# A change to a kernel

A Trainium2 kernel in Tile for eight cores. Each change is traced through the code before it is run; then its result is given, and at the end why.

## The inputs

From the reference program:

~~~python
kernel_name = 'mk_adaln_ffn_d1_seqx_r4_5d9366'
~~~

The reference program's inputs, by name, type and shape, before any split over the cores:

~~~text
x: bfloat16 [8, 256, 256]
cond_256: bfloat16 [8, 64]
L0_cond_q_right: bfloat16 [4, 64]
L0_cond_spectral_gate: bfloat16 [1, 1, 1, 64]
L0_ffn_router_w: bfloat16 [256, 8]
L0_ffn_router_b: bfloat16 [8]
L0_ffn_w1: bfloat16 [8, 256, 2048]
L0_ffn_b1: bfloat16 [8, 2048]
L0_ffn_w2: bfloat16 [8, 1024, 256]
L0_ffn_b2: bfloat16 [8, 256]
~~~

## The kernel

This version passes the check below.

~~~python
import ml_dtypes
import numpy as np
import concourse.bass as bass
import concourse.tile as tile
from concourse import mybir
BF = mybir.dt.bfloat16
F16 = mybir.dt.float16
F32 = mybir.dt.float32
I32 = mybir.dt.int32
ALU = mybir.AluOpType
ACTF = mybir.ActivationFunctionType
AX = mybir.AxisListType
CAPS = (32, 64)
SERVED = 32
GROUPS = [list(range(8))]
CORES = ("core_a", "core_b", "hbm")
def input_shard_spec():
    return {
        "x": (CORES, None, None),
    }
def _quaternion_table():
    left = [[(0, 1), (1, -1), (2, -1), (3, -1)],
            [(1, 1), (0, 1), (3, -1), (2, 1)],
            [(2, 1), (3, 1), (0, 1), (1, -1)],
            [(3, 1), (2, -1), (1, 1), (0, 1)]]
    right = [[(0, 1), (1, -1), (2, -1), (3, -1)],
             [(1, 1), (0, 1), (3, 1), (2, -1)],
             [(2, 1), (3, -1), (0, 1), (1, 1)],
             [(3, 1), (2, 1), (1, -1), (0, 1)]]
    conj = [1, -1, -1, -1]
    t = np.zeros((13, 2, 37), np.float32)
    for jj in range(2):
        for i in range(4):
            for a in range(4):
                q, s = left[i][a]
                t[q, jj, i * 4 + a] = s
        for jt in range(2):
            for a in range(4):
                q, s = right[a][2 * jt + jj]
                t[8 + q, jj, 16 + jt * 4 + a] = s * conj[q]
        t[12, jj, 24] = 1
        for r in range(8):
            t[r, jj, 25 + r] = 1
        for r in range(4):
            t[8 + r, jj, 33 + r] = 1
    return t.reshape(13, 74).astype(ml_dtypes.bfloat16)
def _serve_overflow(tc, ins, sb, ps, xr, oh, pos, over, rev, ones, ident, res):
    nc = tc.nc
    w1, b1, w2, b2 = (ins["L0_ffn_" + n] for n in ("w1", "b1", "w2", "b2"))
    w1v = w1.rearrange("e (k p) f -> p e k f", p=128)
    n_ = SERVED
    loose = dict(channel_multiplier=0, allow_small_or_imprecise_dtypes=True)
    lim = sb.tile([128, 2, 8], F32, name="o_lim")
    for t in range(2):
        nc.gpsimd.iota(lim[:, t, :], [[256, 8]], base=CAPS[t], **loose)
    slot = sb.tile([128, n_], F32, name="o_slot")
    nc.gpsimd.iota(slot[:], [[1, n_]], base=0, **loose)
    steps = sb.tile([1, 8, 8], F32, name="o_steps")
    nc.gpsimd.iota(steps[:], [[0, 8], [n_, 8]], base=0, **loose)
    base = sb.tile([1, 8], F32, name="o_base")
    nc.gpsimd.iota(base[:], [[256, 8]], base=CAPS[0], **loose)
    for t in range(2):
        nc.vector.scalar_tensor_tensor(lim[:, t, :], lim[:, t, :], pos[:, t:t + 1], oh[:, t, :],
                                       op0=ALU.is_le, op1=ALU.mult)
    beyond = sb.tile([128, 2], F32, name="o_beyond")
    nc.vector.reduce_max(beyond[:], lim[:], axis=AX.X)
    posx = sb.tile([128, 2], F32, name="o_posx")
    nc.vector.scalar_tensor_tensor(posx[:], pos[:], 1.0, beyond[:], op0=ALU.add, op1=ALU.mult)
    nc.vector.tensor_scalar_add(posx[:], posx[:], -1.0)
    ov = sb.tile([1, 8], F32, name="o_ov")
    nc.vector.tensor_tensor(ov[:], over[:, 0, :], over[:, 1, :], op=ALU.max)
    rem = sb.tile([1, 8], F32, name="o_rem")
    nc.vector.tensor_scalar_add(rem[:], over[:, 1, :], float(CAPS[1] - CAPS[0]))
    nc.vector.scalar_tensor_tensor(rem[:], ov[:], 0.0, rem[:], op0=ALU.is_gt, op1=ALU.mult)
    nc.vector.tensor_tensor(steps[:], rem[:].unsqueeze(2).to_broadcast([1, 8, 8]), steps[:], op=ALU.is_gt)
    n_steps = sb.tile([1, 1], F32, name="o_n")
    nc.vector.reduce_sum(n_steps[:], steps[:].rearrange("p e i -> p (e i)"), axis=AX.X)
    n_int = sb.tile([1, 1], I32, name="o_ni")
    nc.vector.tensor_copy(n_int[:], n_steps[:])
    top = sb.tile([1, 1], F32, name="o_top")
    hit = sb.tile([1, 8], F32, name="o_hit")
    mine = sb.tile([1, 8], F32, name="o_mine")
    eid = sb.tile([1, 1], I32, name="o_eid")
    off = sb.tile([1, 8], F32, name="o_off8")
    offb = sb.tile([1, 1], BF, name="o_offb")
    offs = sb.tile([128, 1], F32, name="o_off")
    posd = sb.tile([128, 2], F32, name="o_posd")
    go = sb.tile([128, 2, n_], BF, name="o_g")
    got = sb.tile([n_, 2, 128], BF, name="o_gt")
    xg = sb.tile([128, 2, n_], BF, name="o_xg")
    a1 = [sb.tile([128, 2, 512], BF, name=f"o_w1{i}") for i in range(4)]
    a2 = sb.tile([128, 8, 256], BF, name="o_w2")
    c1 = sb.tile([16, 128], BF, name="o_b1r")
    c2 = sb.tile([1, 256], BF, name="o_b2r")
    bias = sb.tile([128, 16], F32, name="o_b1")
    sig = sb.tile([128, 8, n_], BF, name="o_sg")
    h = sb.tile([128, 8, n_], BF, name="o_h")
    ysb = sb.tile([n_, 256], BF, name="o_y")
    count = nc.values_load(n_int[0:1, 0:1], min_val=0, max_val=64)
    with tc.For_i(0, count) as _:
        nc.vector.reduce_max(top[:], rem[:], axis=AX.X)
        nc.vector.scalar_tensor_tensor(hit[:], rem[:], top[:], rev[0:1, 0, :], op0=ALU.is_ge, op1=ALU.mult)
        nc.vector.reduce_max(top[:], hit[:], axis=AX.X)
        nc.vector.tensor_scalar(eid[:], top[:], -1.0, 8.0, op0=ALU.mult, op1=ALU.add)
        nc.vector.tensor_scalar(mine[:], rev[0:1, 0, :], top[:], None, op0=ALU.is_equal)
        nc.vector.tensor_tensor(off[:], mine[:], base[:], op=ALU.mult)
        nc.vector.reduce_max(offb[:], off[:], axis=AX.X)
        nc.vector.scalar_tensor_tensor(rem[:], mine[:], float(-n_), rem[:], op0=ALU.mult, op1=ALU.add)
        nc.vector.scalar_tensor_tensor(base[:], mine[:], float(n_), base[:], op0=ALU.mult, op1=ALU.add)
        e = nc.values_load(eid[0:1, 0:1], engines=[mybir.EngineType.SP], min_val=0, max_val=7)
        for q in range(2):
            for i in (1, 0):
                f0 = i * 1024 + q * 512
                nc.sync.dma_start(a1[2 * q + i][:], w1v[:, bass.ds(e, 1), :, f0:f0 + 512])
            if q == 0:
                nc.sync.dma_start(c1[:], b1[bass.ds(e, 1), :].rearrange("o (j p) -> (o j) p", p=128))
                nc.sync.dma_start(c2[:], b2[bass.ds(e, 1), :])
        nc.sync.dma_start(a2[:], w2[bass.ds(e, 1), :, :].rearrange("o (j p) d -> p (o j) d", p=128))
        op_ = ps.tile([128, 1], F32, tag="b", name="o_op")
        nc.tensor.matmul(op_[:], ones[0:1, 0:128], offb[:], start=True, stop=True)
        nc.vector.tensor_copy(offs[:], op_[:])
        nc.vector.tensor_scalar(posd[:], posx[:], offs[:], None, op0=ALU.subtract)
        for t in range(2):
            nc.vector.tensor_scalar(go[:, t, :], slot[:], posd[:, t:t + 1], None, op0=ALU.is_equal)
        xp = ps.tile([128, 2, n_], F32, tag="b", name="o_xp")
        for d in range(2):
            for t in range(2):
                nc.tensor.matmul(xp[:, d, :], xr[:, t, d * 128:(d + 1) * 128], go[:, t, :],
                                 start=(d == 0 and t == 0), stop=(d == 1 and t == 1))
        nc.vector.tensor_copy(xg[:], xp[:])
        gp = ps.tile([n_, 2, 128], BF, tag="b", name="o_gp")
        for t in range(2):
            nc.tensor.transpose(gp[:, t, :], go[:, t, :], ident[:])
        nc.scalar.copy(got[:], gp[:])
        bp = ps.tile([128, 16], F32, tag="b", name="o_bp")
        nc.tensor.matmul(bp[:], c1[:], ident[0:16, 0:16], start=True, stop=True)
        nc.vector.tensor_copy(bias[:], bp[:])
        for q in range(2):
            hp = ps.tile([128, 4, 2, n_], F32, tag="b", name="o_hp")
            for j in range(4):
                for i in (1, 0):
                    for d in range(2):
                        nc.tensor.matmul(hp[:, j, i, :], a1[2 * q + i][:, d, j * 128:(j + 1) * 128],
                                         xg[:, d, :], start=(j == 0 and i == 1 and d == 0),
                                         stop=(j == 3 and i == 0 and d == 1))
            for j in range(4):
                k = 4 * q + j
                nc.scalar.activation(sig[:, k, :], hp[:, j, 1, :], ACTF.Sigmoid, bias=bias[:, 8 + k:9 + k])
            for j in range(4):
                k = 4 * q + j
                nc.vector.scalar_tensor_tensor(h[:, k, :], hp[:, j, 0, :], bias[:, k:k + 1], sig[:, k, :],
                                               op0=ALU.add, op1=ALU.mult)
        yp = ps.tile([n_, 256], F32, tag="b", name="o_yp")
        nc.tensor.matmul(yp[:], ones[0:1, 0:n_], c2[:], start=True, stop=False)
        for j in range(8):
            nc.tensor.matmul(yp[:], h[:, j, :], a2[:, j, :], start=False, stop=(j == 7))
        nc.scalar.copy(ysb[:], yp[:])
        rp = ps.tile([128, 2, 256], F32, tag="b", name="o_rp")
        for t in range(2):
            nc.tensor.matmul(rp[:, t, :], got[:, t, :], ysb[:], start=(t == 0), stop=(t == 1))
        nc.vector.tensor_tensor(res[:], rp[:], res[:], op=ALU.add)
def kernel(tc, ins, outs):
    nc = tc.nc
    ins = {k: v[tuple(slice(None) for _ in v.shape)] for k, v in ins.items()}
    x, out = ins["x"], outs[0][:, :, :]
    cond, qr, spectral = ins["cond_256"], ins["L0_cond_q_right"], ins["L0_cond_spectral_gate"]
    rw, rb = ins["L0_ffn_router_w"], ins["L0_ffn_router_b"]
    w1, b1, w2, b2 = (ins["L0_ffn_" + n] for n in ("w1", "b1", "w2", "b2"))
    pid = nc.sync.partition_id()
    table = nc.inline_tensor(_quaternion_table(), name="quat_table")
    with (
        tc.sbuf_pool(name="sb", bufs=1) as sb,
        tc.sbuf_pool(name="hp", bufs=6) as hp,
        tc.psum_pool(name="ps", bufs=4) as ps,
        tc.psum_pool(name="psy", bufs=1) as psy,
        tc.manual_schedule(),
    ):
        gs = sb.tile([13, 64], BF, name="gs")
        nc.gpsimd.dma_start(gs[12:13, :], spectral.rearrange("a b c d -> (a b c) d"))
        rwt = sb.tile([64, 4, 8], BF, name="rwt")
        rwv = rw.rearrange("(i c) e -> c i e", c=64)
        nc.gpsimd.dma_start(rwt[:], rwv)
        st = sb.tile([13, 2, 37], BF, name="st")
        nc.scalar.dma_start(st[:], table[:, :].rearrange("r (j c) -> r j c", j=2))
        nc.sync.dma_start(gs[0:8, :], cond[:, :])
        nc.sync.dma_start(gs[8:12, :], qr[:, :])
        xn = sb.tile([128, 2, 256], BF, name="xn")
        nc.scalar.dma_start(xn[:], x[0].rearrange("(p two) d -> p two d", two=2))
        rbt = sb.tile([1, 8], BF, name="rbt")
        nc.scalar.dma_start(rbt[:], rb.unsqueeze(0))
        nc.scalar.preload_act_table(ACTF.Sigmoid)
        w1t = sb.tile([128, 2, 2048], BF, name="w1t")
        w1v = w1.rearrange("e (k p) f -> p e k f", p=128)
        for k in range(2):
            nc.sync.dma_start(w1t[:, k, :], w1v[:, bass.ds(pid, 1), k, :])
        b1r = sb.tile([16, 128], BF, name="b1r")
        nc.sync.dma_start(b1r[:], b1[bass.ds(pid, 1), :].rearrange("o (j p) -> (o j) p", p=128))
        b2r = sb.tile([1, 256], BF, name="b2r")
        nc.sync.dma_start(b2r[:], b2[bass.ds(pid, 1), :])
        w2t = sb.tile([128, 8, 256], BF, name="w2t")
        nc.sync.dma_start(w2t[:], w2[bass.ds(pid, 1), :, :].rearrange("o (j p) d -> p (o j) d", p=128))
        ident = sb.tile([128, 128], BF, name="ident")
        nc.gpsimd.memset(ident[:], 1.0)
        nc.gpsimd.affine_select(
            out=ident[:], in_=ident[:], compare_op=ALU.is_equal, fill=0.0, base=0,
            pattern=[[1, 128]], channel_multiplier=-1,
        )
        tri = sb.tile([128, 128], BF, name="tri")
        nc.gpsimd.memset(tri[:], 1.0)
        nc.gpsimd.affine_select(
            out=tri[:], in_=tri[:], compare_op=ALU.is_gt, fill=0.0, base=0,
            pattern=[[1, 128]], channel_multiplier=-1,
        )
        rev = sb.tile([128, 2, 8], F32, name="rev")
        nc.gpsimd.iota(rev[:], [[0, 2], [-1, 8]], base=8, channel_multiplier=0,
                       allow_small_or_imprecise_dtypes=True)
        erow = sb.tile([1, 2, 8], BF, name="erow")
        nc.gpsimd.iota(erow[:], [[0, 2], [256, 8]], base=0, channel_multiplier=0,
                       allow_small_or_imprecise_dtypes=True)
        wtab = sb.tile([128, 512], F16, name="wtab")
        nc.gpsimd.iota(wtab[:], [[16, 4], [256, 8], [1, 16]], base=0, channel_multiplier=0,
                       allow_small_or_imprecise_dtypes=True)
        res = sb.tile([128, 2, 256], F32, name="res")
        ones = sb.tile([128, 512], BF, name="ones")
        nc.vector.memset(ones[:], 1.0)
        caps = sb.tile([1, 2, 8], F32, name="caps")
        nc.vector.memset(caps[:, 0, :], float(CAPS[0]))
        nc.vector.memset(caps[:, 1, :], float(CAPS[1]))
        half = sb.tile([128, 2], F32, name="half")
        nc.vector.memset(half[:], -0.5)
        bits = sb.tile([128, 2, 8], F32, name="bits")
        for e in range(8):
            nc.vector.memset(bits[:, :, e:e + 1], float(2 ** (7 - e)))
        i2 = sb.tile([128, 64], BF, name="i2")
        nc.vector.tensor_add(i2[:], ident[:, 0:64], ident[:, 64:128])
        yb = [psy.tile([128, 512], F32, name=f"yb{i}") for i in range(4)]
        def keep_warm(n, cols=512):
            for _ in range(n):
                nc.tensor.matmul(yb[3][:, 0:cols], ones[:, 0:128], ones[:, 0:cols], start=True, stop=True)
        keep_warm(4)
        keep_warm(1, 256)
        qp = ps.tile([128, 37], F32, tag="b", name="qp")
        nc.tensor.matmul(qp[0:64, :], gs[:], st[:, 0, :], start=True, stop=True)
        nc.tensor.matmul(qp[64:128, :], gs[:], st[:, 1, :], start=True, stop=True)
        keep_warm(1)
        rwp = ps.tile([128, 4, 8], F32, tag="b", name="rwp")
        for p in (0, 64):
            nc.tensor.matmul(rwp[p:p + 64], ident[0:64, 0:64], rwt[:], start=True, stop=True)
        keep_warm(1, 256)
        xt = sb.tile([128, 2, 2, 128], BF, name="xt")
        xtp = ps.tile([128, 2, 2, 128], BF, tag="b", name="xtp")
        for t in range(2):
            for d in range(2):
                nc.tensor.transpose(xtp[:, t, d, :], xn[:, t, d * 128:(d + 1) * 128], ident[:])
        q = sb.tile([128, 37], F32, name="q")
        nc.vector.tensor_copy(q[:], qp[:])
        sq = sb.tile([128, 12], F32, name="sq")
        nrm = sb.tile([128, 2], F32, name="nrm")
        for i, (a, b) in enumerate(((25, 33), (33, 37))):
            nc.vector.tensor_tensor_reduce(sq[:, a - 25:b - 25], q[:, a:b], q[:, a:b], 1.0, 1e-8,
                                           ALU.mult, ALU.add, nrm[:, i:i + 1])
        rs = sb.tile([128, 2], F32, name="rs")
        nc.gpsimd.tensor_tensor(rs[:], nrm[:], half[:], op=ALU.pow)
        pm = sb.tile([128, 2, 4, 4], F32, name="pm")
        nc.vector.tensor_tensor(
            pm[:],
            q[:, 0:16].rearrange("p (i a) -> p i a", i=4).unsqueeze(1).to_broadcast([128, 2, 4, 4]),
            q[:, 16:24].rearrange("p (t a) -> p t a", t=2).unsqueeze(2).to_broadcast([128, 2, 4, 4]),
            op=ALU.mult,
        )
        rwg = sb.tile([128, 4, 8], F32, name="rwg")
        nc.vector.tensor_scalar(rwg[:], rwp[:], q[:, 24:25], None, op0=ALU.mult)
        m = sb.tile([128, 2, 4], F32, name="m")
        nc.vector.reduce_sum(m[:], pm[:], axis=AX.X)
        rot = sb.tile([128, 8, 64], BF, name="rot")
        mf = m[:].rearrange("p t i -> p (t i)")
        nc.gpsimd.tensor_tensor(
            rot[:], mf.unsqueeze(2).to_broadcast([128, 8, 64]),
            i2[:].unsqueeze(1).to_broadcast([128, 8, 64]), op=ALU.mult)
        for t in range(2):
            nc.scalar.copy(xt[:, t], xtp[:, t])
        wp = sb.tile([128, 2, 8, 4], F32, name="wp")
        nc.vector.tensor_tensor(
            wp[:],
            rwg[:].rearrange("p i e -> p e i").unsqueeze(1).to_broadcast([128, 2, 8, 4]),
            m[:].unsqueeze(2).to_broadcast([128, 2, 8, 4]),
            op=ALU.mult,
        )
        wr = sb.tile([128, 2, 8], F32, name="wr")
        nc.vector.reduce_sum(wr[:], wp[:], axis=AX.X)
        scg = sb.tile([128, 2], F32, name="scg")
        nc.vector.tensor_scalar(scg[:, 1:2], rs[:, 0:1], rs[:, 1:2], q[:, 24:25], op0=ALU.mult, op1=ALU.mult)
        wrh = sb.tile([128, 2, 2, 8], BF, name="wrh")
        nc.vector.tensor_scalar(wrh[:, 0], wr[:], rs[:, 0:1], rs[:, 1:2], op0=ALU.mult, op1=ALU.mult)
        nc.vector.tensor_tensor(scg[:, 0:1], rs[:, 0:1], rs[:, 1:2], op=ALU.mult)
        xts = sb.tile([128, 2, 2, 128], BF, name="xts")
        for t in range(2):
            nc.scalar.activation(xts[:, t], xtp[:, t], ACTF.Copy, scale=scg[:, 1:2])
        nc.vector.scalar_tensor_tensor(wrh[:, 1], wr[:], scg[:, 0:1], wrh[:, 0], op0=ALU.mult,
                                       op1=ALU.subtract)
        rotv = rot[:].rearrange("p (t i) c -> p t (i c)", t=2)
        lg = ps.tile([128, 2, 8], F32, tag="b", name="lg")
        nc.tensor.matmul(lg[:, 0, :], ones[0:1, 0:128], rbt[:], start=True, stop=False)
        nc.tensor.matmul(lg[:, 1, :], ones[0:1, 0:128], rbt[:], start=False, stop=False)
        keep_warm(1, 384)
        for h in range(2):
            for t in range(2):
                for d in range(2):
                    nc.tensor.matmul(lg[:, t, :], xt[:, t, d, :], wrh[:, h, d, :],
                                     start=False, stop=(t == 1 and d == 1 and h == 1))
        rk = ps.tile([128, 2, 8], F32, tag="b", name="rk")
        nc.tensor.matmul(rk[:].rearrange("p t e -> p (t e)"), ones[0:1, 0:128],
                         erow[:].rearrange("p t e -> p (t e)"), start=True, stop=False)
        xr = sb.tile([128, 2, 256], BF, name="xr")
        for t in range(2):
            xrp = ps.tile([128, 256], F32, tag="b", name="xrp")
            for d in range(2):
                nc.tensor.matmul(xrp[:], xts[:, t, d, :], rotv[:, d, :], start=(d == 0), stop=(d == 1))
            nc.scalar.copy(xr[:, t, :], xrp[:])
        keep_warm(1)
        mx = sb.tile([128, 2], F32, name="mx")
        nc.vector.reduce_max(mx[:], lg[:], axis=AX.X)
        hit = sb.tile([128, 2, 8], F32, name="hit")
        hits = sb.tile([128, 2], F32, name="hits")
        for t in range(2):
            nc.vector.scalar_tensor_tensor(hit[:, t, :], lg[:, t, :], mx[:, t:t + 1], bits[:, t, :],
                                           op0=ALU.is_ge, op1=ALU.mult, accum_out=hits[:, t:t + 1])
        oh = sb.tile([128, 2, 8], BF, name="oh")
        nc.vector.scalar_tensor_tensor(oh[:], hit[:], 2.0, hits[:].unsqueeze(2).to_broadcast([128, 2, 8]),
                                       op0=ALU.mult, op1=ALU.is_gt)
        nc.tensor.matmul(rk[:].rearrange("p t e -> p (t e)"), tri[:],
                         oh[:].rearrange("p t e -> p (t e)"), start=False, stop=False)
        nc.tensor.matmul(rk[:, 1, :], ones[:, 0:128], oh[:, 0, :], start=False, stop=True)
        cnt = ps.tile([128, 2, 8], F32, tag="b", name="cnt")
        for c, t in ((0, 0), (1, 0), (1, 1)):
            nc.tensor.matmul(cnt[:, c, :], ones[:, 0:128], oh[:, t, :], start=(c == 0), stop=(t == 1))
        keep_warm(2)
        sel = sb.tile([128, 2, 8], F32, name="sel")
        pos = sb.tile([128, 2], F32, name="pos")
        for t in range(2):
            nc.vector.tensor_tensor_reduce(sel[:, t, :], rk[:, t, :], oh[:, t, :], 1.0, 0.0,
                                           ALU.mult, ALU.add, pos[:, t:t + 1])
        g = sb.tile([128, 2, 512], BF, name="g")
        for t, c0, c1 in ((0, 0, 256), (1, 0, 256), (1, 256, 512)):
            nc.vector.tensor_scalar(g[:, t, c0:c1], wtab[:, c0:c1], pos[:, t:t + 1], None,
                                    op0=ALU.is_equal)
        over = sb.tile([1, 2, 8], F32, name="over")
        nc.vector.tensor_tensor(over[:], cnt[0:1], caps[:], op=ALU.subtract)
        flag = sb.tile([1, 1], I32, name="flag")
        nc.vector.reduce_max(flag[:], over[:].rearrange("p t e -> p (t e)"), axis=AX.X)
        nc.gpsimd.tensor_copy(res[:], xn[:])
        xs = [sb.tile([128, 8, w], BF, name=f"xs{w}") for w in (64, 66)]
        xin = [sb.tile([128, 8, w], BF, name=f"xin{w}") for w in (64, 66)]
        nc.scalar.copy(xs[1][:, :, 64:66], cnt[:, 1, :].unsqueeze(2).to_broadcast([128, 8, 2]))
        yi = [sb.tile([128, 2, 256], BF, name=f"yi{i}") for i in range(2)]
        ys = [sb.tile([128, 2, 256], BF, name=f"ys{i}") for i in range(2)]
        ob = [sb.tile([128, 256], BF, name=f"ob{t}") for t in range(2)]
        every = [sb.tile([128, 8, 256], BF, name=f"every{t}") for t in range(2)]
        with tc.collective(
            replica_groups=GROUPS,
            shared_outs=[a[:] for a in (*xin, *yi, *every)], sems=9,
        ) as cc:
            def dispatch(ph):
                inc = cc.remote_dma_broadcast_einops(
                    xin[ph][:], xs[ph][:], remote_sem=cc.sems[ph], rearrange="R p S f -> S p R f")
                cc.wait_inc(cc.sems[ph], inc, acquire=[xin[ph][:]])
            xgp = [ps.tile([128, 256], F32, tag="b", name="xgp") for d in range(2)]
            for t in range(2):
                for d in range(2):
                    nc.tensor.matmul(xgp[d][:], xr[:, t, d * 128:(d + 1) * 128], g[:, t, 0:256],
                                     start=(t == 0), stop=(t == 1))
            for d in range(2):
                nc.tensor.matmul(yb[d][:, 0:256], xr[:, 1, d * 128:(d + 1) * 128], g[:, 1, 256:512],
                                 start=True, stop=True)
            for ph in range(2):
                for d in range(2):
                    dst = xs[ph][:, :, d * 32:(d + 1) * 32].rearrange("p e (n r) -> p n e r", n=2)
                    src = (yb if ph else xgp)[d][:, 0:256].rearrange("p (n e r) -> p n e r", n=2, e=8)
                    if d == 1:
                        nc.scalar.copy(dst, src)
                    else:
                        nc.vector.tensor_copy(dst, src)
                dispatch(ph)
            overflow = nc.values_load(flag[0:1, 0:1], min_val=-64, max_val=256)
            with tc.If(overflow > 0):
                _serve_overflow(tc, ins, sb, ps, xr, oh, pos, over, rev, ones, ident, res)
            b1p = ps.tile([128, 16], F32, tag="b", name="b1p")
            nc.tensor.matmul(b1p[:], b1r[:], ident[0:16, 0:16], start=True, stop=True)
            b1c = sb.tile([128, 16], F32, name="b1c")
            nc.vector.tensor_copy(b1c[:], b1p[:])
            gt = sb.tile([128, 4, 2, 128], BF, name="gt")
            def transpose_g(t):
                gtp = ps.tile([128, 4, 128], BF, tag="b", name="gtp")
                for n in range(2 + 2 * t):
                    nc.tensor.transpose(gtp[:, n, :], g[:, t, n * 128:(n + 1) * 128], ident[:])
                nc.scalar.copy(gt[:, 0:2 + 2 * t, t, :], gtp[:, 0:2 + 2 * t, :])
            def init_y(ph):
                for n in range(2):
                    nc.tensor.matmul(yb[2 * ph + n][:, 0:256], ones[0:1, 0:128], b2r[:],
                                     start=True, stop=False)
            init_y(0)
            transpose_g(0)
            transpose_g(1)
            hb = [ps.tile([128, 2, 32, 8], F32, tag="b", name=f"hb{i}") for i in range(4)]
            hs = {}
            wide = sb.tile([1, 2], F32, name="wide")
            width = sb.tile([1, 1], I32, name="width")
            shapes = [nc.tensor.shape_register(i) for i in range(2)]
            def measure():
                nc.vector.reduce_max(wide[:, 0:1], xin[1][0:1, :, 64], axis=AX.X)
                nc.vector.tensor_scalar(wide[:, 1:2], wide[:, 0:1], -32.0, 1.0, op0=ALU.add, op1=ALU.max)
                nc.vector.tensor_scalar(width[:], wide[:, 1:2], 32.0, None, op0=ALU.min)
            def set_width():
                w = nc.values_load(width[0:1, 0:1], engines=[mybir.EngineType.PE], min_val=1, max_val=32)
                nc.tensor.move_shape(shapes, [[(1, w), (66, 8)], [(8, w), (1, 8)]])
            def ffn1(ph, j):
                hp_ = hb[j % 4]
                for i, ag in enumerate((1, 0)):
                    for d in range(2):
                        w = w1t[:, d, ag * 1024 + j * 128: ag * 1024 + (j + 1) * 128]
                        src, dst = xin[ph][:, :, d * 32:(d + 1) * 32].rearrange("p k r -> p r k"), hp_[:, i]
                        if ph == 1:
                            src, dst = src.shape_from_register(shapes[0]), dst.shape_from_register(shapes[1])
                        nc.tensor.matmul(dst, w, src, start=(i == 0 and d == 0), stop=(i == 1 and d == 1))
            def gate(ph, j):
                sig = hp.tile([128, 32, 8], BF, tag="sg", name="sg")
                nc.scalar.activation(sig[:], hb[j % 4][:, 0], ACTF.Sigmoid, bias=b1c[:, 8 + j:9 + j])
                return sig
            def apply(ph, j, sig):
                h = hp.tile([128, 32, 8], BF, tag="h", name="h")
                nc.vector.scalar_tensor_tensor(h[:], hb[j % 4][:, 1], b1c[:, j:j + 1], sig[:],
                                               op0=ALU.add, op1=ALU.mult)
                hs[ph, j] = h
            def glu(ph, j):
                apply(ph, j, gate(ph, j))
            def ffn2(ph, j):
                h = hs.pop((ph, j))
                for n in range(2):
                    nc.tensor.matmul(yb[2 * ph + n][:, 0:256], h[:, n * 16:(n + 1) * 16, :], w2t[:, j, :],
                                     start=False, stop=(j == 7))
            def give_back(ph):
                nc.vector.tensor_copy(ys[ph][:, 0, :], yb[2 * ph][:, 0:256])
                nc.scalar.copy(ys[ph][:, 1, :], yb[2 * ph + 1][:, 0:256])
                inc = cc.remote_dma_broadcast_einops(
                    yi[ph][:], ys[ph][:], remote_sem=cc.sems[2 + ph],
                    rearrange="R (r S) n d -> S (R r) n d")
                cc.wait_inc(cc.sems[2 + ph], inc, acquire=[yi[ph][:]])
            ov = out.rearrange("b (p t) d -> t p b d", t=2)
            ops = []
            def combine(t, n0, n1):
                if n0 == 0:
                    ops.append(yb[t][:, 256:512])
                for n in range(n0, n1):
                    nc.tensor.matmul(ops[t], gt[:, n, t, :], yi[n // 2][:, n % 2, :],
                                     start=(n == 0), stop=(n == 1 + 2 * t))
            sent = {}
            def finish(t, pieces):
                nc.vector.tensor_tensor(ob[t][:], ops[t], res[:, t, :], op=ALU.add)
                for k in range(pieces):
                    part = slice(k * 128 // pieces, (k + 1) * 128 // pieces)
                    sem = cc.sems[4 + t + k]
                    inc = cc.remote_dma_broadcast_einops(
                        every[t][part], ob[t][part], remote_sem=sem, repeat="R p f -> S p R f")
                    sent.setdefault(t, []).append((sem, inc, part))
            def store(t, p0, p1, queue):
                queue.dma_start(ov[t][p0:p1], every[t][p0:p1])
            def arrive(t, queues=()):
                for i, (sem, inc, part) in enumerate(sent[t]):
                    cc.wait_inc(sem, inc, acquire=[every[t][part]])
                    if queues:
                        store(t, part.start, part.stop, queues[i])
            for j in range(8):
                ffn1(0, j)
                glu(0, j)
                if j == 2:
                    init_y(1)
                    measure()
                if j == 6:
                    set_width()
                if j >= 2:
                    ffn2(0, j - 2)
            ffn1(1, 0)
            glu(1, 0)
            ffn2(0, 6)
            ffn1(1, 1)
            sig = gate(1, 1)
            ffn2(0, 7)
            give_back(0)
            apply(1, 1, sig)
            ffn1(1, 2)
            glu(1, 2)
            ffn2(1, 0)
            ffn1(1, 3)
            glu(1, 3)
            ffn2(1, 1)
            ffn1(1, 4)
            glu(1, 4)
            ffn2(1, 2)
            combine(0, 0, 2)
            finish(0, 1)
            ffn1(1, 5)
            glu(1, 5)
            ffn1(1, 6)
            glu(1, 6)
            ffn1(1, 7)
            glu(1, 7)
            for j in range(3, 7):
                ffn2(1, j)
            combine(1, 0, 2)
            ffn2(1, 7)
            give_back(1)
            arrive(0)
            store(0, 0, 64, nc.scalar)
            for _ in range(10):
                nc.tensor.matmul(hb[0][:, 0].rearrange("p r k -> p (r k)"), ones[:, 0:128], ones[:, 0:256],
                                 start=True, stop=True)
            combine(1, 2, 4)
            finish(1, 4)
            store(0, 64, 128, nc.gpsimd)
            arrive(1, (nc.sync, nc.scalar, nc.sync, nc.scalar))
~~~

## The check

Each version is built for the chip and then run in the instruction-level simulator with its race detector on. The run must end, and the outputs must be finite and agree with the reference within bounds. A version can fail by a data race, a semaphore race, a deadlock, NaN or inf, wrong values, a read of memory that it has not written, or a refusal by the build. The simulator fills memory that was never written with NaN and refuses most reads of bytes that still belong to an earlier tile. Tile gives a tile its slot at its first write; tiles of one tag take their slots in the order in which the code first writes them, while other ready work may be reordered; a deadlock over slots is found when the kernel is built.

## Change 1, to the kernel above

~~~diff
--- before.py
+++ after.py
@@ -170,7 +170,7 @@
     table = nc.inline_tensor(_quaternion_table(), name="quat_table")
     with (
         tc.sbuf_pool(name="sb", bufs=1) as sb,
-        tc.sbuf_pool(name="hp", bufs=6) as hp,
+        tc.sbuf_pool(name="hp", bufs=7) as hp,
         tc.psum_pool(name="ps", bufs=4) as ps,
         tc.psum_pool(name="psy", bufs=1) as psy,
         tc.manual_schedule(),
@@ -242,11 +242,10 @@
         qp = ps.tile([128, 37], F32, tag="b", name="qp")
         nc.tensor.matmul(qp[0:64, :], gs[:], st[:, 0, :], start=True, stop=True)
         nc.tensor.matmul(qp[64:128, :], gs[:], st[:, 1, :], start=True, stop=True)
-        keep_warm(1)
+        keep_warm(1, 320)
         rwp = ps.tile([128, 4, 8], F32, tag="b", name="rwp")
         for p in (0, 64):
             nc.tensor.matmul(rwp[p:p + 64], ident[0:64, 0:64], rwt[:], start=True, stop=True)
-        keep_warm(1, 256)
         xt = sb.tile([128, 2, 2, 128], BF, name="xt")
         xtp = ps.tile([128, 2, 2, 128], BF, tag="b", name="xtp")
         for t in range(2):
@@ -286,13 +285,13 @@
             m[:].unsqueeze(2).to_broadcast([128, 2, 8, 4]),
             op=ALU.mult,
         )
+        scg = sb.tile([128, 2], F32, name="scg")
+        nc.vector.tensor_tensor(scg[:, 0:1], rs[:, 0:1], rs[:, 1:2], op=ALU.mult)
         wr = sb.tile([128, 2, 8], F32, name="wr")
         nc.vector.reduce_sum(wr[:], wp[:], axis=AX.X)
-        scg = sb.tile([128, 2], F32, name="scg")
-        nc.vector.tensor_scalar(scg[:, 1:2], rs[:, 0:1], rs[:, 1:2], q[:, 24:25], op0=ALU.mult, op1=ALU.mult)
+        nc.vector.tensor_tensor(scg[:, 1:2], scg[:, 0:1], q[:, 24:25], op=ALU.mult)
         wrh = sb.tile([128, 2, 2, 8], BF, name="wrh")
-        nc.vector.tensor_scalar(wrh[:, 0], wr[:], rs[:, 0:1], rs[:, 1:2], op0=ALU.mult, op1=ALU.mult)
-        nc.vector.tensor_tensor(scg[:, 0:1], rs[:, 0:1], rs[:, 1:2], op=ALU.mult)
+        nc.vector.tensor_scalar(wrh[:, 0], wr[:], scg[:, 0:1], None, op0=ALU.mult)
         xts = sb.tile([128, 2, 2, 128], BF, name="xts")
         for t in range(2):
             nc.scalar.activation(xts[:, t], xtp[:, t], ACTF.Copy, scale=scg[:, 1:2])
@@ -302,7 +301,7 @@
         lg = ps.tile([128, 2, 8], F32, tag="b", name="lg")
         nc.tensor.matmul(lg[:, 0, :], ones[0:1, 0:128], rbt[:], start=True, stop=False)
         nc.tensor.matmul(lg[:, 1, :], ones[0:1, 0:128], rbt[:], start=False, stop=False)
-        keep_warm(1, 384)
+        keep_warm(1)
         for h in range(2):
             for t in range(2):
                 for d in range(2):
@@ -381,26 +380,25 @@
                     else:
                         nc.vector.tensor_copy(dst, src)
                 dispatch(ph)
-            overflow = nc.values_load(flag[0:1, 0:1], min_val=-64, max_val=256)
-            with tc.If(overflow > 0):
-                _serve_overflow(tc, ins, sb, ps, xr, oh, pos, over, rev, ones, ident, res)
             b1p = ps.tile([128, 16], F32, tag="b", name="b1p")
             nc.tensor.matmul(b1p[:], b1r[:], ident[0:16, 0:16], start=True, stop=True)
-            b1c = sb.tile([128, 16], F32, name="b1c")
-            nc.vector.tensor_copy(b1c[:], b1p[:])
-            gt = sb.tile([128, 4, 2, 128], BF, name="gt")
-            def transpose_g(t):
-                gtp = ps.tile([128, 4, 128], BF, tag="b", name="gtp")
+            gtp = ps.tile([128, 6, 128], BF, tag="b", name="gtp")
+            for t in range(2):
                 for n in range(2 + 2 * t):
-                    nc.tensor.transpose(gtp[:, n, :], g[:, t, n * 128:(n + 1) * 128], ident[:])
-                nc.scalar.copy(gt[:, 0:2 + 2 * t, t, :], gtp[:, 0:2 + 2 * t, :])
+                    nc.tensor.transpose(gtp[:, 2 * t + n, :], g[:, t, n * 128:(n + 1) * 128], ident[:])
             def init_y(ph):
                 for n in range(2):
                     nc.tensor.matmul(yb[2 * ph + n][:, 0:256], ones[0:1, 0:128], b2r[:],
                                      start=True, stop=False)
+            init_y(1)
+            overflow = nc.values_load(flag[0:1, 0:1], min_val=-64, max_val=256)
+            with tc.If(overflow > 0):
+                _serve_overflow(tc, ins, sb, ps, xr, oh, pos, over, rev, ones, ident, res)
             init_y(0)
-            transpose_g(0)
-            transpose_g(1)
+            b1c = sb.tile([128, 16], F32, name="b1c")
+            nc.vector.tensor_copy(b1c[:], b1p[:])
+            gt = sb.tile([128, 6, 128], BF, name="gt")
+            nc.scalar.copy(gt[:], gtp[:])
             hb = [ps.tile([128, 2, 32, 8], F32, tag="b", name=f"hb{i}") for i in range(4)]
             hs = {}
             wide = sb.tile([1, 2], F32, name="wide")
@@ -451,7 +449,7 @@
                 if n0 == 0:
                     ops.append(yb[t][:, 256:512])
                 for n in range(n0, n1):
-                    nc.tensor.matmul(ops[t], gt[:, n, t, :], yi[n // 2][:, n % 2, :],
+                    nc.tensor.matmul(ops[t], gt[:, 2 * t + n, :], yi[n // 2][:, n % 2, :],
                                      start=(n == 0), stop=(n == 1 + 2 * t))
             sent = {}
             def finish(t, pieces):
@@ -462,18 +460,14 @@
                     inc = cc.remote_dma_broadcast_einops(
                         every[t][part], ob[t][part], remote_sem=sem, repeat="R p f -> S p R f")
                     sent.setdefault(t, []).append((sem, inc, part))
-            def store(t, p0, p1, queue):
-                queue.dma_start(ov[t][p0:p1], every[t][p0:p1])
-            def arrive(t, queues=()):
-                for i, (sem, inc, part) in enumerate(sent[t]):
+            def arrive(t, queues):
+                for (sem, inc, part), queue in zip(sent[t], queues):
                     cc.wait_inc(sem, inc, acquire=[every[t][part]])
-                    if queues:
-                        store(t, part.start, part.stop, queues[i])
+                    queue.dma_start(ov[t][part], every[t][part])
             for j in range(8):
                 ffn1(0, j)
                 glu(0, j)
                 if j == 2:
-                    init_y(1)
                     measure()
                 if j == 6:
                     set_width()
@@ -489,32 +483,29 @@
             apply(1, 1, sig)
             ffn1(1, 2)
             glu(1, 2)
-            ffn2(1, 0)
             ffn1(1, 3)
             glu(1, 3)
-            ffn2(1, 1)
+            ffn2(1, 0)
             ffn1(1, 4)
             glu(1, 4)
-            ffn2(1, 2)
+            ffn2(1, 1)
+            ffn1(1, 5)
             combine(0, 0, 2)
             finish(0, 1)
-            ffn1(1, 5)
             glu(1, 5)
             ffn1(1, 6)
             glu(1, 6)
             ffn1(1, 7)
             glu(1, 7)
-            for j in range(3, 7):
+            for j in range(2, 7):
                 ffn2(1, j)
             combine(1, 0, 2)
             ffn2(1, 7)
             give_back(1)
-            arrive(0)
-            store(0, 0, 64, nc.scalar)
+            arrive(0, (nc.sync,))
             for _ in range(10):
                 nc.tensor.matmul(hb[0][:, 0].rearrange("p r k -> p (r k)"), ones[:, 0:128], ones[:, 0:256],
                                  start=True, stop=True)
             combine(1, 2, 4)
             finish(1, 4)
-            store(0, 64, 128, nc.gpsimd)
             arrive(1, (nc.sync, nc.scalar, nc.sync, nc.scalar))
~~~

### Trace

**Step 1. The hunks.**
- `hp` pool: `bufs=6` becomes 7. Tags `sg` and `h`, 512 B a tile per partition.
- Warm-up matmuls: one goes from 512 to 320 columns, the 256 one goes away, and the 384 one becomes 512. All write `yb[3]`.
- `scg`, `wrh`: `scg[:, 0:1]` is formed first, `scg[:, 1:2]` and `wrh[:, 0]` derive from it.
- `b1p` and one merged `gtp` [128, 6, 128] (tag `b`, 4 slots) are written before the `If`. `init_y(1)` moves before it, and `b1c` and `gt` are read out after it.
- `combine` indexes `gt[:, 2 * t + n, :]`.
- `store` is folded into `arrive(t, queues)`.
- `init_y(1)` leaves `j == 2`.
- The second phase is reordered: `ffn2(1, 0)`, `ffn2(1, 1)`, `ffn1(1, 5)` and the tail `range(2, 7)`.
- Output 0 is now one store on sync instead of two halves on scalar and gpsimd.

**Step 2. `hp` slots.** Does the later `ffn2` hold more `h` tiles than there are slots? At `glu(1, 3)` the tiles h0 to h3 of phase 1 are live, since `ffn2(0, 7)` has been written already. That is four. After `ffn2(1, 0)`, `glu(1, 4)` and `ffn2(1, 1)`, h2, h3 and h4 remain. `glu(1, 5)`, `glu(1, 6)`, `glu(1, 7)` bring h2 to h7, six tiles, against seven slots. `sig` dies in its own `apply`. Growth is 2 × 512 B. No slot wait can close a cycle here.

**Step 3. Warm-ups.** `yb[3][:, 0:320]` and `[:, 0:512]` fit one bank and `ones` has 512 columns. The operands are the same. The `lg` group sits in a different tile, hence a different bank, so `start=True` on `yb[3]` cannot clear its bits. The group in `yb[3]` that matters opens at `init_y(1)`, and the last `keep_warm(2)` comes earlier on the same engine. Closed.

**Step 4. `scg`.** Who writes each operand before its read? `rs` comes from the gpsimd `pow`, `q` from the copy out of `qp`. `scg[:, 0:1]` is written by the moved `tensor_tensor`, then read by `nc.vector.tensor_tensor(scg[:, 1:2], scg[:, 0:1], q[:, 24:25], ...)`. Both inputs are SBUF starting at partition 0, so the Trainium skill's warning on two SBUF inputs in different quadrants does not apply. Tile supplies the same-engine waits.

Values: `wrh[:, 0]` is bf16(wr·s) with s = rs0·rs1. `wrh[:, 1]` is wr·s − `wrh[:, 0]`, now the residue of the same fp32 product. The split is at least as exact as before, so routing should not move. `xts` scales by s·q24, the old value up to an fp32 rounding.

Could moving the multiply ahead of `reduce_sum` for `wr` block gpsimd? `rs` needs only `nrm` and `half`. `rot` needs `m`, reduced earlier on vector. No cycle.

**Step 5. Tag `b` around the `If`.** This is the serious question: `b1p` and `gtp` stay live across a block that itself takes `op_`, `xp`, `gp`, `bp`, two `o_hp`, `yp` and `rp`. Their releases depend on `nc.vector.tensor_copy(b1c[:], b1p[:])` and `nc.scalar.copy(gt[:], gtp[:])`, both after the block.

Slots before the block: `rk` is freed by the `sel` reads, `cnt` by `over` and by the scalar copy into `xs[1]`, and both `xgp` by the phase 0 copies. `b1p` takes one slot and `gtp` another, leaving two for the block.

Inside one trip: `op_` is freed by the copy to `offs`, `xp` by the copy to `xg`, `gp` by the copy to `got`, `bp` by the copy to `bias`. Each `o_hp` is freed by its sigmoids and `scalar_tensor_tensor`s, `yp` by `ysb`, `rp` by the add into `res`. None needs a second tile still in PSUM, so one slot would suffice and two are there. Slots come from a free pool.

A strict rotation would instead give `gp` the slot of `b1p`, which is released only after the block, and that would be a build deadlock. The allocation from free slots closes it; a small doubt remains because the allocator's code is not printed.

**Step 6. `hb` afterwards.** `hb[0..3]` need all four slots. `b1c` and `gt` copies precede `ffn1(0, 0)` in the code and wait only on finished PE work. `gate(0, 0)` reads `b1c`, written before. Closed.

**Step 7. `gtp`.** 6 × 128 × 2 B = 1536 B, inside one 2 KiB bank. Indices: t=0 gives 0, 1; t=1 gives 2, 3, 4, 5. All 6 are written before the full copy. The skill's PSUM page says a 2-byte transpose clears the bank's bits and overwrites; nothing accumulates there, and even unit-step runs land in place. `combine(0)` reads blocks 0, 1 and `combine(1)` reads 2 to 5, matching what was written. In the older layout `gt[:, 2:4, 0]` was unwritten; here nothing is.

**Step 8. Early `init_y(1)`.** It opens `yb[2]` and `yb[3]` columns 0:256 with `start=True, stop=False`. `b2r` is loaded earlier on sync. Does a later `start=True` hit these banks? The block uses `ps` banks, `ops` live in `yb[0]` and `yb[1]`, and the final ten matmuls use `hb[0]`. So the bits hold until `ffn2(1, 0..7)` accumulates. `init_y(0)` still follows the copies out of `yb[0]` and `yb[1]`, whose dependencies Tile tracks.

**Step 9. Second phase.** `ffn1(1, 4)` rewrites `hb[0]` after `apply(1, 0)`; `ffn1(1, 5)` rewrites `hb[1]` after `apply(1, 1)`; `ffn1(1, 6)` waits for `apply(1, 2)`. `combine(0, 0, 2)` waits on `yi[0]`, filled by every core's `give_back(0)`, which is earlier in the code on each core. On vector, `finish(0)` precedes `apply(1, 5)`; on PE, `ffn1(1, 5)` precedes `combine`. Neither needs the other backwards. `ffn2` covers 0, 1, then 2 to 6, then 7, eight in all, with `stop` on 7.

`combine(0)`'s first matmul clears the bits of bank `yb[0]`, whose lower group ended at `ffn2(0, 7)` and is read out in `give_back(0)`. `combine(1, 0, 2)` does likewise in `yb[1]`, and no start comes before `combine(1, 2, 4)`.

**Step 10. Stores.** `sent[0]` has one entry, semaphore 4, part 0:128. `sent[1]` has four, semaphores 5 to 8. `zip` pairs 1 with 1 and 4 with 4. Each `dma_start` reads `every[t][part]` after its `wait_inc` with that acquire. Rows 0:128 of `ov[0]` are covered once. `arrive(0)` needs only `finish(0)` of all cores, written earlier, so the sync store cannot hold back something it depends on.

**Step 11. Weighing.** No certain fault appears. The riskiest change is keeping `b1p` and `gtp` in PSUM across the overflow block; two free slots and the copy after each inner tile close it. The forecast is a pass, with a slot deadlock at build as the leading alternative.

Verdict before the run: it passes the check (chance of passing: 83 in 100).

### Result

The version deadlocked.

~~~text
concourse.bass_interp.DeadlockException: Deadlock detected!
Tile o_op_427 (needed by I-326, BassTileConditionalBlock from kernel.py::395) is waiting for a slot of tag 'b' of pool 'ps' (bufs=4); only 2 of that tag's slots are held (by b1p_301, gtp_303), but this control-flow block can't start until as many are free as its body uses.
If the tiles on a line above must be live at the same time, raise bufs= for their tag or give some of them another tag.
Core 0, ins I-511, InstMatmult from kernel.py::391 deadlocked waiting for instruction I-326, BassTileConditionalBlock from kernel.py::395 to start in instruction I-511
Core 0, ins I-512, InstMatmult from kernel.py::391 deadlocked waiting for instruction I-511, InstMatmult from kernel.py::391 to start in instruction I-512
Core 0, ins I-514, InstTensorCopy from kernel.py::399 deadlocked waiting for instruction I-326, BassTileConditionalBlock from kernel.py::395 to start in instruction I-514
Core 0, ins I-516, InstTensorCopy from kernel.py::401 deadlocked waiting for instruction I-326, BassTileConditionalBlock from kernel.py::395 to start in instruction I-516
Core 0, ins I-523, InstMatmult from kernel.py::422 deadlocked waiting for instruction I-508, InstMatmult from kernel.py::160 to start in instruction I-523
Core 0, ins I-523, InstMatmult from kernel.py::422 deadlocked waiting for instruction I-512, InstMatmult from kernel.py::391 to start in instruction I-523
Core 0, ins I-524, InstMatmult from kernel.py::422 deadlocked waiting for instruction I-508, InstMatmult from kernel.py::160 to start in instruction I-524
Core 0, ins I-524, InstMatmult from kernel.py::422 deadlocked waiting for instruction I-523, InstMatmult from kernel.py::422 to start in instruction I-524
Core 0, ins I-525, InstMatmult from kernel.py::422 deadlocked waiting for instruction I-524, InstMatmult from 
~~~

## Trying a fix

The message says that the conditional block needs slots of tag 'b' of pool 'ps' (bufs=4), that `b1p` and `gtp` hold 2, and that the block cannot start until as many are free as its body uses. Step 5 let one free slot suffice by reusing it inside the body. The hold is circular: `b1p` is released by the copy into `b1c`, and `gtp` by the copy into `gt`; change 1 writes both copies after the `If`, so they queue behind the block that waits for their slots. The list of waiting instructions is cut off. A repair can release both tiles before the block. Moving the two copies ahead of the `If` does that and keeps the early bias matmul, transposes and `init_y(1)`; `yb` belongs to pool `psy` and holds no slot of tag 'b'.

~~~diff
--- before.py
+++ after.py
@@ -392,12 +392,12 @@
                                      start=True, stop=False)
             init_y(1)
+            b1c = sb.tile([128, 16], F32, name="b1c")
+            nc.vector.tensor_copy(b1c[:], b1p[:])
+            gt = sb.tile([128, 6, 128], BF, name="gt")
+            nc.scalar.copy(gt[:], gtp[:])
             overflow = nc.values_load(flag[0:1, 0:1], min_val=-64, max_val=256)
             with tc.If(overflow > 0):
                 _serve_overflow(tc, ins, sb, ps, xr, oh, pos, over, rev, ones, ident, res)
             init_y(0)
-            b1c = sb.tile([128, 16], F32, name="b1c")
-            nc.vector.tensor_copy(b1c[:], b1p[:])
-            gt = sb.tile([128, 6, 128], BF, name="gt")
-            nc.scalar.copy(gt[:], gtp[:])
             hb = [ps.tile([128, 2, 32, 8], F32, tag="b", name=f"hb{i}") for i in range(4)]
             hs = {}
~~~

Both copies depend only on finished PE work written before them, so `b1p` and `gtp` are released and all 4 slots of tag 'b' can be free at the block, as in the version that passed. `b1c` and `gt` are SBUF tiles of the same sizes, and nothing in the block touches them. The remaining risk is a fault hidden by the build's stop, in the reordered second phase or the single store for output 0; the trace shows none, so a pass is likely. Chance of passing: 88 in 100.

The patched version passed the check.

The run confirms that releasing `b1p` and `gtp` before the `If` lets the version pass; the patched version was not run on a chip. The patch cures the fault for the check. It gives up reading the two tiles out after the block, which now follows both copies. Writing `b1p` and `gtp` after the block, as the first kernel did, would also mend it, at the price of the early PE work.

## Why change 1 failed

A Tile `If` is scheduled as one unit, and it starts only when as many slots of a tag are free as its body uses; the message states the second half. The body writes eight tiles of tag `b` per trip, more than the pool has slots. Two free slots were refused, so the demand is likely all four; its exact size is not printed. In the first kernel no tile of that tag was held over the block.

On a chip. The build stops while the instructions are being ordered, so no program exists and nothing reaches a chip.

The trace in hindsight. Step 5 went wrong. It found the right place and the two held slots, then closed on "one slot would suffice and two are there" and "The allocation from free slots closes it". Liveness inside the body was assumed to set the demand. That Tile schedules an `If` as a discrete unit could be known beforehand; that the block needs as many free slots as its body uses is stated only by the message. The printed code shows seven `ps.tile(..., tag="b", ...)` calls in the body, one of them run twice, `bufs=4`, and both readers below the block, enough to suspect it.

Step 5's side remark holds as a conditional: under a strict rotation after `b1p` and `gtp`, `op_` and `xp` take the other two slots and `gp` comes back to that of `b1p`. But the message names `o_op`, the first tile, so rotation was not the mechanism.

Step 6 is false as well. It says that the `b1c` and `gt` copies "wait only on finished PE work", but where change 1 put them they also wait for the block, so the slots that `hb` needs never come free. In the patched version they stand before the block, and that wait is gone.

Step 11 repeats Step 5's error in "two free slots and the copy after each inner tile close it", and so ranked the true fault only as the alternative.

To carry over. When a change makes a tile live across a Tile `If`, count the slots of its tag left free against what the block's body uses as a whole, not against the peak live inside it.
